# A change to a kernel

A Trainium2 kernel in Tile for eight cores. Each change is traced through the code before it is run; then its result is given, and at the end why.

## The inputs

From the reference program:

~~~python
kernel_name = 'mk_perceiver_d1_seqx_r8_b615aa'
~~~

The reference program's inputs, by name, type and shape, before any split over the cores:

~~~text
x: bfloat16 [32, 32, 128]
ctx_1024: bfloat16 [32, 257, 128]
L0_xattn_wq: bfloat16 [128, 128]
L0_xattn_bq: bfloat16 [128]
L0_xattn_wk: bfloat16 [128, 128]
L0_xattn_bk: bfloat16 [128]
L0_xattn_wv: bfloat16 [128, 128]
L0_xattn_bv: bfloat16 [128]
L0_xattn_wo: bfloat16 [128, 128]
L0_xattn_bo: bfloat16 [128]
L0_attn_WA: bfloat16 [128, 128]
L0_attn_WB: bfloat16 [128, 128]
L0_attn_WAf: bfloat16 [128, 128]
L0_attn_WBf: bfloat16 [128, 128]
L0_attn_w1: bfloat16 [1, 128]
L0_attn_w2: bfloat16 [1, 128]
L0_attn_b: bfloat16 [1]
L0_attn_Wc: bfloat16 [1, 128]
L0_ffn_gate_kernel: bfloat16 [128, 8]
L0_ffn_w0: bfloat16 [8, 128, 512]
L0_ffn_w1: bfloat16 [8, 128, 512]
L0_ffn_wo: bfloat16 [8, 512, 128]
~~~

## The kernel

This version passes the check below. Lines that stand in the diff are not repeated here, as marked.

~~~python
import numpy as np
import ml_dtypes
# ... lines 3 to 94 stand in the diff
            nc.sync.dma_start(out=w0s[:, e, :], in_=ins["L0_ffn_w0"][e, :, :].rearrange("e d f -> d e f"))
# ... lines 96 to 349 stand in the diff
~~~

## The check

Each version is built for the chip and then run in the instruction-level simulator with its race detector on. The run must end, and the outputs must be finite and agree with the reference within bounds. A version can fail by a data race, a semaphore race, a deadlock, NaN or inf, wrong values, a read of memory that it has not written, or a refusal by the build. The simulator fills memory that was never written with NaN and refuses most reads of bytes that still belong to an earlier tile. Tile gives a tile its slot at its first write; tiles of one tag take their slots in the order in which the code first writes them, while other ready work may be reordered; a deadlock over slots is found when the kernel is built. The race detector takes semaphore waits and drains, with what follows from them, as order. Queue order serves between TensorE's matmuls and transposes, except in the row-tile case below; on another engine it does not order a compute instruction's write after an earlier compute instruction's read, whatever the distance. It also counts as data races, when nothing orders them, two engines on one PSUM bank and 32-partition quadrant, reads included; two matmuls from different row tiles of one tiling mode into one bank and quadrant; and two Pool instructions in which different Q7 cores both read or both write the same 16 partitions, the cores being counted from each operand's start partition. A wait on an engine's compute instruction covers its earlier compute instructions. Most reads of SBUF or PSUM bytes last written under another tensor's name are refused, padding included.

## Change 1, to the kernel above

~~~diff
--- before.py
+++ after.py
@@ -3,92 +3,103 @@
 import concourse.bass as bass
 import concourse.tile as tile
 from concourse import mybir
+from concourse.masks import make_identity
 from concourse.kernels.custom_comms.mesh import tile_mesh_allgather_device
 BF = mybir.dt.bfloat16
 F32 = mybir.dt.float32
+I32 = mybir.dt.int32
 ACT = mybir.ActivationFunctionType
 ALU = mybir.AluOpType
 AX = mybir.AxisListType
 ET = mybir.EngineType
+RSQRT_SEED = 0x5F3759DF
+DEN_LO, DEN_HI = 1e-20, 1e20
 def input_shard_spec():
     ax = ("core_a", "core_b", "hbm")
     return {"x": (ax, None, None), "ctx_1024": (ax, None, None)}
 def _consts():
     p = np.arange(128)[:, None]
-    c = np.arange(128)[None, :]
-    ident = (p == c) * 1.0
-    neg = -ident
-    m16 = np.repeat((p // 8 == np.arange(16)[None, :]) * 1.0, 32, axis=1)
-    m4 = np.repeat(((p % 32) // 8 == np.arange(4)[None, :]) * 1.0, 32, axis=1)
-    mbj = np.zeros((128, 4, 4, 4))
-    for b in range(4):
-        for j in range(4):
-            mbj[32 * j:32 * j + 32, b, b, j] = 1.0
-    mbj = mbj.reshape(128, 64)
-    mvb = (p == np.arange(16)[None, :]) * 1.0
-    h4m = (p // 32 == np.arange(4)[None, :]) * 1.0
+    m4s = ((p % 32) // 8 == np.arange(4)[None, :]) * 8.0 ** -0.5
+    hm = (p // 32 == np.arange(32)[None, :]) * 1.0
     sel = (p % 32 == np.arange(32)[None, :]) * 1.0
+    c = np.arange(16)[None, :]
+    mvb = (p == 32 * (c // 4) + c % 4) * 1.0
     t = p % 32
-    negmid = -ident * ((t >= 1) & (t <= 30))
-    e0 = (t == 0) * 1.0
-    e31 = (t == 31) * 1.0
-    parts = dict(ident=ident, neg=neg, m16=m16, m4=m4, mbj=mbj, mvb=mvb, h4m=h4m, sel=sel,
-                 negmid=negmid, e0=e0, e31=e31)
+    negmid = -0.5 * (p == np.arange(64)[None, :]) * ((t >= 1) & (t <= 30))
+    parts = dict(m4s=m4s, hm=hm, sel=sel, mvb=mvb, negmid=negmid)
     off, cols, o = {}, [], 0
     for k, v in parts.items():
         off[k] = (o, o + v.shape[1])
         o += v.shape[1]
         cols.append(v)
-    tab = np.concatenate(cols, axis=1)
-    if tab.shape[1] % 2:
-        tab = np.concatenate([tab, np.zeros((128, 1))], axis=1)
-    return tab.astype(ml_dtypes.bfloat16), off
+    return np.concatenate(cols, axis=1).astype(ml_dtypes.bfloat16), off
 def kernel(tc, ins, outs):
     nc = tc.nc
     tab_np, off = _consts()
     NT = tab_np.shape[1]
     tab_d = nc.inline_tensor(tab_np, name="ctab")
     x_d, ctx_d, out_d = ins["x"], ins["ctx_1024"], outs[0]
+    uid = [0]
     def col(name):
         return ins[name][:].rearrange("(p o) -> p o", o=1)
     with tc.sbuf_pool(name="sb", bufs=1) as sb, tc.psum_pool(name="big", bufs=2) as pbig, \
             tc.psum_pool(name="sm", bufs=2) as psm, tc.psum_pool(name="pv", bufs=2) as ppv, \
             nc.allow_low_precision("bf16 working tiles"):
         def T(shape, dt=BF, name=None):
-            return sb.tile(shape, dt, name=name)
+            uid[0] += 1
+            return sb.tile(shape, dt, name=f"{name}_{uid[0]}")
+        def SM(shape, dt=F32, name=None):
+            uid[0] += 1
+            return psm.tile(shape, dt, name=f"{name}_{uid[0]}", tag="sm")
+        def BIG(shape, name):
+            uid[0] += 1
+            return pbig.tile(shape, F32, name=f"{name}_{uid[0]}", tag="big")
+        def PVT(shape, name, dt=F32):
+            uid[0] += 1
+            return ppv.tile(shape, dt, name=f"{name}_{uid[0]}", tag="pv")
         tab = T([128, NT], name="tab")
         xb = T([128, 128], name="xb")
-        ctxs = T([128, 4, 256], name="ctxs")
+        xg = T([64, 2, 128], name="xg")
+        ctxs = [T([128, 2, 256], name=f"ctxs{g}") for g in range(2)]
         codd = T([4, 128], name="codd")
         wq = T([128, 128], name="wq"); wk = T([128, 128], name="wk")
         wv = T([128, 128], name="wv"); wo = T([128, 128], name="wo")
         WB = T([128, 128], name="WB"); WBf = T([128, 128], name="WBf")
         bq = T([128, 1], name="bq"); bk = T([128, 1], name="bk"); bv = T([128, 1], name="bv")
         w1c = T([128, 1], name="w1c"); w2c = T([128, 1], name="w2c")
-        w1b = T([128, 128], name="w1b"); w2b = T([128, 128], name="w2b")
-        bob = T([128, 128], name="bob"); bb = T([128, 1], name="bb")
+        Wedge = T([64, 128], name="Wedge")
+        bob = T([64, 128], name="bob"); bb = T([64, 1], name="bb")
         gk = T([128, 8], name="gk")
         w0s = T([128, 8, 512], name="w0s"); w1s = T([128, 8, 512], name="w1s")
         wos = T([128, 8, 4, 128], name="wos")
+        ident = T([128, 128], name="ident")
+        identf = T([128, 128], F32, name="identf")
+        def ctx_src(g):
+            return ctx_d[2 * g:2 * g + 2, 0:256, :].rearrange("b (p r) d -> p b (r d)", r=2)
         nc.sync.dma_start(out=xb[:], in_=x_d[:, :, :].rearrange("b t d -> (b t) d"))
-        nc.sync.dma_start(out=ctxs[:], in_=ctx_d[:, 0:256, :].rearrange("b (p r) d -> p b (r d)", r=2))
+        nc.scalar.dma_start(out=ctxs[0][:], in_=ctx_src(0))
+        nc.sync.dma_start(out=wk[:], in_=ins["L0_xattn_wk"][:, :])
+        nc.scalar.dma_start(out=wq[:], in_=ins["L0_xattn_wq"][:, :])
+        nc.sync.dma_start(out=ctxs[1][:], in_=ctx_src(1))
         nc.scalar.dma_start(out=tab[:], in_=tab_d[:, :])
-        nc.scalar.dma_start(out=wk[:], in_=ins["L0_xattn_wk"][:, :])
-        nc.sync.dma_start(out=wq[:], in_=ins["L0_xattn_wq"][:, :])
-        nc.gpsimd.dma_start(out=codd[:], in_=ctx_d[:, 256, :])
+        nc.sync.dma_start(out=wv[:], in_=ins["L0_xattn_wv"][:, :])
+        nc.scalar.dma_start(out=wo[:], in_=ins["L0_xattn_wo"][:, :])
         nc.gpsimd.dma_start(out=bk[:], in_=col("L0_xattn_bk"))
         nc.gpsimd.dma_start(out=bq[:], in_=col("L0_xattn_bq"))
-        nc.scalar.dma_start(out=wv[:], in_=ins["L0_xattn_wv"][:, :])
-        nc.sync.dma_start(out=wo[:], in_=ins["L0_xattn_wo"][:, :])
+        nc.gpsimd.dma_start(out=codd[:], in_=ctx_d[:, 256, :])
         nc.sync.dma_start(out=WB[:], in_=ins["L0_attn_WB"][:, :])
         nc.sync.dma_start(out=WBf[:], in_=ins["L0_attn_WBf"][:, :])
+        make_identity(nc, ident[:])
+        nc.gpsimd.memset(Wedge[:], 0.0)
+        nc.gpsimd.dma_start(out=xg[:], in_=x_d[:, :, :].rearrange("(g b) t d -> (b t) g d", g=2))
+        nc.gpsimd.dma_start(out=bob[:], in_=ins["L0_xattn_bo"][:].partition_broadcast(64))
         nc.gpsimd.dma_start(out=bv[:], in_=col("L0_xattn_bv"))
-        nc.gpsimd.dma_start(out=bob[:], in_=ins["L0_xattn_bo"][:].partition_broadcast(128))
+        nc.gpsimd.dma_start(out=bb[:], in_=ins["L0_attn_b"][:].partition_broadcast(64))
+        for s in range(2):
+            nc.gpsimd.dma_start(out=Wedge[32 * s:32 * s + 1, :], in_=ins["L0_attn_w1"][:, :])
+            nc.gpsimd.dma_start(out=Wedge[32 * s + 31:32 * s + 32, :], in_=ins["L0_attn_w2"][:, :])
         nc.sync.dma_start(out=w1c[:], in_=ins["L0_attn_w1"][0, :].rearrange("(p o) -> p o", o=1))
         nc.sync.dma_start(out=w2c[:], in_=ins["L0_attn_w2"][0, :].rearrange("(p o) -> p o", o=1))
-        nc.gpsimd.dma_start(out=w1b[:], in_=ins["L0_attn_w1"][0, :].partition_broadcast(128))
-        nc.gpsimd.dma_start(out=w2b[:], in_=ins["L0_attn_w2"][0, :].partition_broadcast(128))
-        nc.gpsimd.dma_start(out=bb[:], in_=ins["L0_attn_b"][:].partition_broadcast(128))
         nc.sync.dma_start(out=gk[:], in_=ins["L0_ffn_gate_kernel"][:, :])
         for h in range(2):
             e = slice(4 * h, 4 * h + 4)
@@ -96,254 +107,375 @@
             nc.sync.dma_start(out=w1s[:, e, :], in_=ins["L0_ffn_w1"][e, :, :].rearrange("e d f -> d e f"))
             nc.sync.dma_start(out=wos[:, e, :, :].rearrange("p e c d -> p e (c d)"),
                               in_=ins["L0_ffn_wo"][e, :, :].rearrange("e (p c) d -> p e (c d)", c=4))
-        def cst(k):
+        def cst(k, n=128):
             a, b = off[k]
-            return tab[:, a:b]
-        ident, neg = cst("ident"), cst("neg")
-        neg2 = neg.unsqueeze(1).to_broadcast([128, 2, 128])
+            return tab[0:n, a:b]
         xn = T([128, 128], name="xn"); xnT = T([128, 128], name="xnT")
-        xbo = T([128, 128], F32, name="xbo")
+        xbo = T([64, 2, 128], F32, name="xbo")
         wT = T([128, 4, 128], name="wT")
         WBT = T([128, 129], name="WBT"); WBfT = T([128, 129], name="WBfT")
-        ctxT = T([128, 4, 257], name="ctxT")
-        KT = T([128, 4, 257], name="KT")
-        Va = T([128, 4, 2, 4, 33], name="Va")
+        ctxT = [T([128, 2, 256], name=f"ctxT{g}") for g in range(2)]
+        coT = T([128, 4], name="coT")
+        KT = [T([128, 2, 256], name=f"KT{g}") for g in range(2)]
+        Ko = T([128, 4], name="Ko")
+        Va = [T([128, 2, 2, 4, 33], name=f"Va{g}") for g in range(2)]
         VB = T([128, 4, 4, 33], name="VB")
-        crep = T([128, 128], name="crep")
-        Kodd = T([128, 4, 128], name="Kodd")
-        qT = T([128, 4, 32], name="qT")
-        Qe = T([128, 4, 16, 32], name="Qe")
-        Q4 = T([128, 4, 4, 32], name="Q4")
-        mx = T([128, 128], name="mx")
-        P = T([128, 4, 4, 2, 128], name="P")
-        Podd = T([128, 128], name="Podd")
-        Wedge = T([128, 128], name="Wedge")
-        Ua = T([128, 129], name="Ua")
-        nc.gpsimd.memset(Va[:], 1.0)
-        nc.gpsimd.memset(crep[:], 0.0)
-        nc.gpsimd.memset(Kodd[:], 0.0)
-        nc.gpsimd.memset(mx[:], 0.0)
-        nc.gpsimd.memset(Ua[:], 0.0)
+        Kodd = T([128, 4, 32], name="Kodd")
+        Q4 = T([128, 2, 4, 2, 32], name="Q4")
+        ones = T([128, 1], name="ones")
+        mine = T([64, 2, 128], name="mine")
+        safe = T([128, 2, 8], name="safe")
+        Ua = [T([128, 65], name=f"Ua{g}") for g in range(2)]
         warm = T([128, 1], F32, name="warm")
         nc.vector.memset(warm[:], 0.0)
         nc.scalar.activation(warm[:], warm[:], ACT.Exp)
-        def ln_stats(xin, nm):
-            st = T([128, 6], F32, name="st" + nm)
-            mv = T([128, 2], F32, name="mv" + nm)
-            rs = T([128, 1], F32, name="rs" + nm)
+        for g in range(2):
+            nc.gpsimd.memset(Va[g][:, :, :, :, 32], 1.0)
+            nc.gpsimd.memset(Ua[g][:], 0.0)
+        nc.gpsimd.memset(ones[:], 1.0)
+        def ln(xin, out, n):
+            st = T([n, 6], F32, name="st")
+            mv = T([n, 2], F32, name="mv")
             nc.vector.bn_stats(st[:], xin)
             nc.vector.bn_aggr(mv[:], st[:])
-            nc.scalar.activation(rs[:], mv[:, 1:2], ACT.Ln, bias=1e-5)
-            nc.scalar.activation(rs[:], rs[:], ACT.Exp, scale=-0.5)
-            return mv, rs
+            ve = T([n, 1], F32, name="ve"); y = T([n, 1], F32, name="y"); t = T([n, 1], F32, name="t")
+            nc.vector.tensor_scalar(ve[:], mv[:, 1:2], 1e-5, None, ALU.add)
+            nc.vector.tensor_scalar(y[:].bitcast(I32), ve[:].bitcast(I32), 1, None, ALU.logical_shift_right)
+            nc.vector.tensor_scalar(y[:].bitcast(I32), y[:].bitcast(I32), -1, RSQRT_SEED, ALU.mult, ALU.add)
+            for _ in range(2):
+                nc.vector.tensor_scalar(t[:], ve[:], y[:], y[:], ALU.mult, ALU.mult)
+                nc.vector.tensor_scalar(t[:], t[:], -0.5, 1.5, ALU.mult, ALU.add)
+                nc.vector.tensor_tensor(y[:], y[:], t[:], ALU.mult)
+            nc.vector.tensor_scalar(out, xin, mv[:, 0:1], y[:, 0:1], ALU.subtract, ALU.mult)
         with tc.manual_schedule(engines={ET.PE}):
-            mv, rs = ln_stats(xb[:], "1")
-            nc.vector.tensor_scalar(xn[:], xb[:], mv[:, 0:1], rs[:, 0:1], ALU.subtract, ALU.mult)
-            wps = psm.tile([128, 4, 128], BF, name="wps", tag="sm")
-            cps = pbig.tile([128, 8, 128], BF, name="cps", tag="big")
-            cop = psm.tile([128, 4], BF, name="cop", tag="sm")
-            for b in range(4):
-                for r in range(2):
-                    nc.tensor.transpose(cps[:, b * 2 + r, :], ctxs[:, b, r * 128:(r + 1) * 128], ident)
-            nc.tensor.transpose(cop[:], codd[:], tab[0:4, 0:4])
+            wps = PVT([128, 6 * 128 + 4], "wps", BF)
+            prj = PVT([128, 512], "prj")
+            X0 = BIG([128, 2, 512], "X0")
+            cps0 = X0[:, 0, 0:256].bitcast(BF)
+            k0 = X0[:, 1, :]
             for i, w in enumerate((wk, wq)):
-                nc.tensor.transpose(wps[:, i, :], w[:], ident)
-            nc.vector.tensor_copy(wT[:, 0:2, :], wps[:, 0:2, :])
-            nc.vector.tensor_copy(ctxT[:, 0:2, 0:256].rearrange("p b (r k) -> p b r k", r=2),
-                                  cps[:, 0:4, :].rearrange("p (b r) k -> p b r k", r=2))
-            nc.scalar.activation(ctxT[:, 2:4, 0:256].rearrange("p b (r k) -> p b r k", r=2),
-                                 cps[:, 4:8, :].rearrange("p (b r) k -> p b r k", r=2), ACT.Copy)
-            nc.vector.tensor_copy(ctxT[:, :, 256], cop[:])
-            xps = ppv.tile([128, 128], BF, name="xps", tag="pv")
-            nc.tensor.transpose(xps[:], xn[:], ident)
+                nc.tensor.transpose(wps[:, i * 128:(i + 1) * 128], w[:], ident[:])
+            nc.vector.tensor_copy(wT[:, 0:2, :].rearrange("p a b -> p (a b)"), wps[:, 0:256])
+            ln(xb[:], xn[:], 128)
+            def ctx_tr(g, dst):
+                for b in range(2):
+                    for r in range(2):
+                        nc.tensor.transpose(dst[:, (b * 2 + r) * 128:(b * 2 + r + 1) * 128],
+                                            ctxs[g][:, b, r * 128:(r + 1) * 128], ident[:])
+            ctx_tr(0, cps0)
+            nc.scalar.activation(ctxT[0][:, 0, :], cps0[:, 0:256], ACT.Copy)
+            nc.vector.tensor_copy(ctxT[0][:, 1, :], cps0[:, 256:512])
+            xps = SM([128, 128], BF, "xps")
+            nc.tensor.transpose(xps[:], xn[:], ident[:])
             nc.vector.tensor_copy(xnT[:], xps[:])
-            kps = pbig.tile([128, 2, 512], F32, name="kps", tag="big")
-            kop = ppv.tile([128, 4], F32, name="kop", tag="pv")
-            for h in range(2):
-                nc.tensor.matmul(kps[:, h, :].rearrange("p (b k) -> p b k", b=2), lhsT=wT[:, 0, :],
-                                 rhs=ctxT[:, 2 * h:2 * h + 2, 0:256])
-            nc.tensor.matmul(kop[:], lhsT=wT[:, 0, :], rhs=ctxT[:, :, 256])
-            nc.scalar.activation(KT[:, :, 0:256], kps[:].rearrange("p h (b k) -> p (h b) k", b=2), ACT.Identity, bias=bk[:])
-            nc.scalar.activation(KT[:, :, 256], kop[:], ACT.Identity, bias=bk[:])
-            qps = psm.tile([128, 128], F32, name="qps", tag="sm")
-            nc.tensor.matmul(qps[:], lhsT=wT[:, 1, :], rhs=xnT[:])
-            nc.vector.tensor_scalar(qT[:].rearrange("p b q -> p (b q)"), qps[:], bq[:], float(8 ** -0.5), ALU.add, ALU.mult)
-            m16 = cst("m16").rearrange("p (h q) -> p h q", h=16)
-            for b in range(4):
-                nc.vector.tensor_tensor(Qe[:, b, :, :], qT[:, b, :].unsqueeze(1).to_broadcast([128, 16, 32]), m16, ALU.mult)
-            m4 = cst("m4").rearrange("p (h q) -> p h q", h=4)
-            for b in range(4):
-                nc.gpsimd.tensor_tensor(Q4[:, b, :, :], qT[:, b, :].unsqueeze(1).to_broadcast([128, 4, 32]), m4, ALU.mult)
-            nc.gpsimd.tensor_tensor(Kodd[:, :, 0:16], KT[:, :, 256].unsqueeze(2).to_broadcast([128, 4, 16]),
-                                    cst("mbj").rearrange("p (b x) -> p b x", b=4), ALU.mult)
-            wps2 = ppv.tile([128, 4, 128], BF, name="wps2", tag="pv")
+            nc.tensor.matmul(k0, lhsT=wT[:, 0, :], rhs=ctxT[0][:].rearrange("p b k -> p (b k)"))
+            nc.scalar.activation(KT[0][:, 0, :], k0[:, 0:256], ACT.Identity, bias=bk[:])
+            nc.vector.tensor_scalar(KT[0][:, 1, :], k0[:, 256:512], bk[:, 0:1], None, ALU.add)
+            nc.tensor.matmul(prj[:, 0:128], lhsT=wT[:, 1, :], rhs=xnT[:])
+            m4s = cst("m4s").unsqueeze(2)
+            for g in range(2):
+                nc.vector.scalar_tensor_tensor(
+                    Q4[:, g, :, :, :].rearrange("p h b q -> p h (b q)"),
+                    prj[:, 64 * g:64 * g + 64].unsqueeze(1).to_broadcast([128, 4, 64]),
+                    bq[:, 0:1], m4s.to_broadcast([128, 4, 64]), ALU.add, ALU.mult)
             for i, w in enumerate((wv, wo, WB, WBf)):
-                nc.tensor.transpose(wps2[:, i, :], w[:], ident)
-            nc.vector.tensor_copy(wT[:, 2:4, :], wps2[:, 0:2, :])
-            nc.vector.tensor_copy(WBT[:, 0:128], wps2[:, 2, :])
-            nc.vector.tensor_copy(WBfT[:, 0:128], wps2[:, 3, :])
-            vps = pbig.tile([128, 8, 128], F32, name="vps", tag="big")
-            for b in range(4):
-                for r in range(2):
-                    nc.tensor.matmul(vps[:, b * 2 + r, :], lhsT=ctxT[:, b, r * 128:(r + 1) * 128], rhs=wT[:, 2, :])
-            for h in range(2):
-                nc.scalar.activation(Va[:, 2 * h:2 * h + 2, :, :, 0:32].rearrange("p b r j d -> p (b r) j d"),
-                                     vps[:, 4 * h:4 * h + 4, :].rearrange("p x (j d) -> p x j d", j=4), ACT.Copy)
-            nc.gpsimd.tensor_copy(crep[:, 0:16].rearrange("p (b j) -> p b j", b=4),
-                                  ctxT[:, :, 256].unsqueeze(2).to_broadcast([128, 4, 4]))
-            vop = psm.tile([128, 128], F32, name="vop", tag="sm")
-            nc.tensor.matmul(vop[:], lhsT=crep[:], rhs=wT[:, 2, :])
-            mvb = cst("mvb").rearrange("p (b j) -> p b j", b=4)
-            for b in range(4):
-                nc.vector.tensor_tensor(VB[:, b, :, 0:32], vop[:].rearrange("p (j d) -> p j d", j=4),
-                                        mvb[:, b, :].unsqueeze(2).to_broadcast([128, 4, 32]), ALU.mult)
-            nc.gpsimd.tensor_copy(VB[:, :, :, 32], mvb)
-            gps = psm.tile([128, 2], F32, name="gps", tag="sm")
-            nc.tensor.matmul(gps[:, 0:1], lhsT=WB[:], rhs=w1c[:])
-            nc.tensor.matmul(gps[:, 1:2], lhsT=WBf[:], rhs=w2c[:])
-            nc.vector.tensor_copy(WBT[:, 128:129], gps[:, 0:1])
-            nc.vector.tensor_copy(WBfT[:, 128:129], gps[:, 1:2])
-            nc.gpsimd.tensor_tensor(xbo[:], xb[:], bob[:], ALU.add)
-            e0 = T([128, 2], F32, name="e0")
-            nc.gpsimd.tensor_copy(e0[:], tab[:, off["e0"][0]:off["e0"][0] + 2])
-            nc.gpsimd.tensor_scalar(w1b[:], w1b[:], e0[:, 0:1], None, ALU.mult)
-            nc.gpsimd.tensor_scalar(w2b[:], w2b[:], e0[:, 1:2], None, ALU.mult)
-            nc.gpsimd.tensor_tensor(Wedge[:], w1b[:], w2b[:], ALU.add)
-            PV = [ppv.tile([128, 2, 4, 33], F32, name=f"PV{i}", tag="pv") for i in range(2)]
-            def scoresA(u):
+                nc.tensor.transpose(wps[:, (i + 2) * 128:(i + 3) * 128], w[:], ident[:])
+            nc.vector.tensor_copy(wT[:, 2:4, :].rearrange("p a b -> p (a b)"), wps[:, 256:512])
+            nc.vector.tensor_scalar(WBT[:, 0:128], wps[:, 512:640], 0.5, None, ALU.mult)
+            nc.vector.tensor_scalar(WBfT[:, 0:128], wps[:, 640:768], 0.5, None, ALU.mult)
+            P = T([128, 4, 4, 2, 128], name="P")
+            Podd = T([128, 128], name="Podd")
+            def q4(b, j):
+                return Q4[32 * j:32 * j + 32, b // 2, :, b % 2, :]
+            def scores(u):
                 b, jp = u // 2, u % 2
-                A = pbig.tile([128, 2, 512], F32, name="A", tag="big")
-                for j2 in range(2):
-                    j = jp * 2 + j2
-                    nc.tensor.matmul(A[:, j2, 0:257], lhsT=Qe[:, b, 4 * j:4 * j + 4, :], rhs=KT[:, b, :])
-                nc.vector.tensor_reduce(mx[:, 4 * b + 2 * jp:4 * b + 2 * jp + 2], A[:, :, 0:257], AX.X, ALU.max)
-            def scoresS(u):
-                b, jp = u // 2, u % 2
-                S = psm.tile([128, 2, 2, 128], F32, name="S", tag="sm")
+                S = BIG([128, 2, 512], "S")
                 for c in range(2):
-                    nc.tensor.matmul(S[:, :, c, :], lhsT=KT[:, b, c * 128:(c + 1) * 128],
-                                     rhs=Qe[:, b, 8 * jp:8 * jp + 8, :].rearrange("p (j h) q -> p j (h q)", j=2),
-                                     start=(c == 0), stop=False, skip_group_check=True)
-                for j2 in range(2):
-                    k = 4 * b + 2 * jp + j2
-                    nc.tensor.matmul(S[:, j2, :, :], lhsT=mx[:, k:k + 1].to_broadcast([128, 128]), rhs=neg2,
-                                     start=False, stop=(j2 == 1), skip_group_check=True)
-                nc.scalar.activation(P[:, b, 2 * jp:2 * jp + 2, :, :], S[:], ACT.Exp)
-            def pv(u):
+                    for j2 in range(2):
+                        j = 2 * jp + j2
+                        nc.tensor.matmul(S[:, j2, c * 128:(c + 1) * 128],
+                                         lhsT=KT[b // 2][32 * j:32 * j + 32, b % 2, c * 128:(c + 1) * 128], rhs=q4(b, j),
+                                         start=(c == 0), stop=(c == 1), skip_group_check=True)
+                nc.scalar.activation(P[:, b, 2 * jp:2 * jp + 2, :, :].rearrange("p j c x -> p j (c x)"), S[:, :, 0:256], ACT.Exp)
+            def pv(u, PV):
                 b, jp = u // 2, u % 2
                 for j2 in range(2):
                     j = jp * 2 + j2
                     for c in range(2):
-                        nc.tensor.matmul(PV[b // 2][:, b % 2, j, :], lhsT=P[:, b, j, c, :], rhs=Va[:, b, c, j, :],
+                        nc.tensor.matmul(PV[:, b % 2, j, :], lhsT=P[:, b, j, c, :], rhs=Va[b // 2][:, b % 2, c, j, :],
                                          start=(u % 4 == 0 and j2 == 0 and c == 0), stop=False, skip_group_check=True)
-            scoresA(0)
-            scoresA(1)
-            for u in range(8):
-                if u + 2 < 8:
-                    scoresA(u + 2)
-                scoresS(u)
-                if u >= 2:
-                    pv(u - 2)
-            So = psm.tile([128, 128], F32, name="So", tag="sm")
-            for b in range(4):
-                nc.tensor.matmul(So[:], lhsT=Kodd[:, b, :], rhs=Q4[:, b, :, :].rearrange("p h q -> p (h q)"), start=(b == 0), stop=False)
-            nc.tensor.matmul(So[:], lhsT=mx[:], rhs=neg, start=False, stop=True)
-            nc.scalar.activation(Podd[:], So[:], ACT.Exp)
-            pv(6)
-            pv(7)
-            for b in range(4):
-                nc.tensor.matmul(PV[b // 2][:, b % 2, :, :], lhsT=Podd[:], rhs=VB[:, b, :, :],
-                                 start=False, stop=(b % 2 == 1), skip_group_check=True)
-            rec = T([128, 16], F32, name="rec")
-            rm = T([128, 16, 4], F32, name="rm")
-            ctxm = T([128, 4, 128], name="ctxm")
-            h4m = cst("h4m").unsqueeze(1)
-            for i in range(2):
-                nc.vector.reciprocal(rec[:, 8 * i:8 * i + 8], PV[i][:, :, :, 32].rearrange("p b j -> p (b j)"))
-                nc.vector.tensor_tensor(rm[:, 8 * i:8 * i + 8, :], rec[:, 8 * i:8 * i + 8].unsqueeze(2).to_broadcast([128, 8, 4]),
-                                        h4m.to_broadcast([128, 8, 4]), ALU.mult)
-                nc.vector.tensor_tensor(ctxm[:, 2 * i:2 * i + 2, :].rearrange("p b (j h d) -> p (b j) h d", j=4, h=4),
-                                        PV[i][:, :, :, 0:32].rearrange("p b j (h d) -> p (b j) h d", h=4),
-                                        rm[:, 8 * i:8 * i + 8, :].unsqueeze(3).to_broadcast([128, 8, 4, 8]), ALU.mult)
-            cTp = psm.tile([128, 4, 32], F32, name="cTp", tag="sm")
-            for b in range(4):
-                nc.tensor.matmul(cTp[:, b, :], lhsT=ctxm[:, b, :], rhs=cst("sel"))
-            cT = T([128, 128], name="cT")
-            nc.vector.tensor_copy(cT[:], cTp[:].rearrange("p b q -> p (b q)"))
-            ao = psm.tile([128, 128], F32, name="ao", tag="sm")
-            nc.tensor.matmul(ao[:], lhsT=bv[:, 0:1].to_broadcast([128, 128]), rhs=wT[:, 3, :], start=True, stop=False)
-            nc.tensor.matmul(ao[:], lhsT=cT[:], rhs=wT[:, 3, :], start=False, stop=True)
-            x1 = T([128, 128], F32, name="x1")
-            nc.vector.tensor_tensor(x1[:], ao[:], xbo[:], ALU.add)
-            mv, rs = ln_stats(x1[:], "2")
-            u2 = T([128, 128], name="u2")
-            nc.vector.tensor_scalar(u2[:], x1[:], mv[:, 0:1], rs[:, 0:1], ALU.subtract, ALU.mult)
-            ups = ppv.tile([128, 128], BF, name="ups", tag="pv")
-            nc.tensor.transpose(ups[:], u2[:], ident)
-            Uv = Ua[:, 0:128].rearrange("p (b t) -> p b t", b=4)
-            nc.vector.tensor_copy(Uv[:, :, 1:32], ups[:].rearrange("p (b t) -> p b t", b=4)[:, :, 1:32])
-            junk = T([128, 128], name="junk")
-            edge = T([128, 1], F32, name="edge")
-            nc.vector.scalar_tensor_tensor(junk[:], u2[:], 1.0, Wedge[:], ALU.mult, ALU.mult, accum_out=edge[:])
-            eh = T([128, 1], F32, name="eh")
-            nc.vector.tensor_scalar(eh[:], edge[:], bb[:], 0.5, ALU.add, ALU.mult)
-            zps = psm.tile([128, 129], F32, name="zps", tag="sm")
-            nc.tensor.matmul(zps[:, 0:128], lhsT=cst("negmid"), rhs=u2[:], start=True, stop=False, skip_group_check=True)
-            nc.tensor.matmul(zps[:], lhsT=Ua[:, 0:128], rhs=WBT[:], start=False, stop=False, skip_group_check=True)
-            nc.tensor.matmul(zps[:], lhsT=Ua[:, 1:129], rhs=WBfT[:], start=False, stop=True, skip_group_check=True)
-            x1u = T([128, 128], F32, name="x1u")
-            nc.gpsimd.tensor_tensor(x1u[:], x1[:], u2[:], ALU.add)
-            gam = T([128, 1], F32, name="gam")
-            nc.scalar.activation(gam[:], zps[:, 128:129], ACT.Tanh, bias=eh[:], scale=0.5)
-            nc.vector.tensor_scalar(gam[:], gam[:], 1.0, 0.5, ALU.add, ALU.mult)
-            x2 = T([128, 128], F32, name="x2")
-            nc.vector.scalar_tensor_tensor(x2[:], zps[:, 0:128], gam[:, 0:1], x1u[:], ALU.mult, ALU.add)
-            mv, rs = ln_stats(x2[:], "3")
-            u3 = T([128, 128], name="u3")
-            nc.vector.tensor_scalar(u3[:], x2[:], mv[:, 0:1], rs[:, 0:1], ALU.subtract, ALU.mult)
-            u3p = ppv.tile([128, 128], BF, name="u3p", tag="pv")
-            nc.tensor.transpose(u3p[:], u3[:], ident)
-            u3T = T([128, 128], name="u3T")
-            nc.vector.tensor_copy(u3T[:], u3p[:])
-            lg = psm.tile([128, 8], F32, name="lg", tag="sm")
-            nc.tensor.matmul(lg[:], lhsT=u3T[:], rhs=gk[:])
-            top = T([128, 8], F32, name="top")
-            lgs = T([128, 8], F32, name="lgs")
-            nc.vector.tensor_copy(lgs[:], lg[:])
-            nc.vector.max(top[:], lgs[:])
-            ns = T([128, 1], F32, name="ns")
-            nc.vector.tensor_scalar(ns[:], top[:, 0:1], top[:, 1:2], -0.5, ALU.add, ALU.mult)
-            th = T([128, 8], F32, name="th")
-            nc.scalar.activation(th[:], lgs[:], ACT.Tanh, bias=ns[:], scale=1.0)
-            msk = T([128, 8], F32, name="msk")
-            nc.vector.tensor_scalar(msk[:], lgs[:], top[:, 1:2], 0.5, ALU.is_ge, ALU.mult)
-            g = T([128, 8], F32, name="g")
-            nc.vector.scalar_tensor_tensor(g[:], th[:], 1.0, msk[:], ALU.add, ALU.mult)
-            accs = [x2]
-            hT = [T([128, 4, 128], name=f"hT{i}") for i in range(2)]
-            sl = [T([128, 4, 128], name=f"sl{i}") for i in range(2)]
-            def up(e):
-                H = pbig.tile([128, 2, 4, 128], F32, name="H", tag="big")
-                w0v = w0s[:, e, :].rearrange("p (m c) -> p c m", c=4)
-                w1v = w1s[:, e, :].rearrange("p (m c) -> p c m", c=4)
-                for c in range(4):
-                    nc.tensor.matmul(H[:, 0, c, :], lhsT=w0v[:, c, :], rhs=u3T[:])
-                for c in range(4):
-                    nc.tensor.matmul(H[:, 1, c, :], lhsT=w1v[:, c, :], rhs=u3T[:])
-                nc.scalar.activation(sl[e % 2][:], H[:, 0, :, :], ACT.Silu)
-                nc.vector.tensor_tensor(hT[e % 2][:], H[:, 1, :, :], sl[e % 2][:], ALU.mult)
-            def down(e):
-                y = psm.tile([128, 128], F32, name="y", tag="sm")
-                for c in range(4):
-                    nc.tensor.matmul(y[:], lhsT=hT[e % 2][:, c, :], rhs=wos[:, e, c, :], start=(c == 0), stop=(c == 3))
-                acc = T([128, 128], F32 if e < 7 else BF, name=f"acc{e}")
-                nc.vector.scalar_tensor_tensor(acc[:], y[:], g[:, e:e + 1], accs[-1][:], ALU.mult, ALU.add)
-                accs.append(acc)
-            up(0)
-            for e in range(8):
-                if e + 1 < 8:
-                    up(e + 1)
-                down(e)
-        every = T([128, 8, 128], name="every")
-        tile_mesh_allgather_device(tc, every[:], accs[-1][:], "R p f -> S p R f", replica_groups=[list(range(8))])
-        nc.sync.dma_start(out=out_d[:, :, :].rearrange("(r b) t d -> (b t) r d", r=8), in_=every[:])
+            def pv_odd(g, PV):
+                for b in range(2):
+                    nc.tensor.matmul(PV[:, b, :, :], lhsT=Podd[:], rhs=VB[:, 2 * g + b, :, :],
+                                     start=False, stop=(b == 1), skip_group_check=True)
+            def vproj(g, ps, eng):
+                for b in range(2):
+                    for r in range(2):
+                        nc.tensor.matmul(ps[:, b * 2 + r, :], lhsT=ctxT[g][:, b, r * 128:(r + 1) * 128], rhs=wT[:, 2, :])
+                nc.vector.tensor_copy(Va[g][:, :, :, :, 0:32].rearrange("p b r j d -> p (b r) j d"),
+                                      ps[:].rearrange("p x (j d) -> p x j d", j=4))
+            scores(0)
+            scores(1)
+            vproj(0, SM([128, 4, 128], name="v0"), None)
+            cps1 = SM([128, 512], BF, "cps1")
+            ctx_tr(1, cps1)
+            nc.vector.tensor_copy(ctxT[1][:].rearrange("p b k -> p (b k)"), cps1[:])
+            pv0 = None
+            k1 = SM([128, 512], name="k1")
+            nc.tensor.matmul(k1[:], lhsT=wT[:, 0, :], rhs=ctxT[1][:].rearrange("p b k -> p (b k)"))
+            nc.vector.tensor_scalar(KT[1][:].rearrange("p b k -> p (b k)"), k1[:], bk[:, 0:1], None, ALU.add)
+            nc.tensor.transpose(wps[:, 768:772], codd[:], ident[0:4, 0:4])
+            nc.vector.tensor_copy(coT[:], wps[:, 768:772])
+            nc.tensor.matmul(prj[:, 256:260], lhsT=wT[:, 0, :], rhs=coT[:])
+            nc.vector.tensor_scalar(Ko[:], prj[:, 256:260], bk[:, 0:1], None, ALU.add)
+            nc.gpsimd.tensor_tensor(Kodd[:], Ko[:].unsqueeze(2).to_broadcast([128, 4, 32]),
+                                    cst("hm").unsqueeze(1).to_broadcast([128, 4, 32]), ALU.mult)
+            crep = T([128, 128], name="crep")
+            nc.gpsimd.tensor_copy(crep[:].rearrange("p (b r) -> p b r", b=4), coT[:].unsqueeze(2).to_broadcast([128, 4, 32]))
+            nc.tensor.matmul(prj[:, 128:256], lhsT=crep[:], rhs=wT[:, 2, :])
+            mvb = cst("mvb").rearrange("p (b j) -> p b j", b=4)
+            nc.vector.tensor_tensor(VB[:, :, :, 0:32], prj[:, 128:256].rearrange("p (j d) -> p j d", j=4).unsqueeze(1).to_broadcast([128, 4, 4, 32]),
+                                    mvb.unsqueeze(3).to_broadcast([128, 4, 4, 32]), ALU.mult)
+            nc.gpsimd.tensor_copy(VB[:, :, :, 32], mvb)
+            nc.tensor.matmul(prj[:, 260:261], lhsT=WB[:], rhs=w1c[:])
+            nc.tensor.matmul(prj[:, 261:262], lhsT=WBf[:], rhs=w2c[:])
+            nc.vector.tensor_copy(WBT[:, 128:129], prj[:, 260:261])
+            nc.vector.tensor_copy(WBfT[:, 128:129], prj[:, 261:262])
+            nc.gpsimd.tensor_tensor(xbo[:], xg[:], bob[:].unsqueeze(1).to_broadcast([64, 2, 128]), ALU.add)
+            def odd_scores(mxo=None):
+                So = SM([128, 128], name="So")
+                for b in range(4):
+                    nc.tensor.matmul(So[32 * b:32 * b + 32, :], lhsT=Kodd[:, b, :], rhs=Q4[:, b // 2, :, b % 2, :],
+                                     start=True, stop=mxo is None, skip_group_check=True)
+                if mxo is not None:
+                    nc.tensor.matmul(So[:], lhsT=mxo[0][:].rearrange("p b j -> p (b j)"), rhs=mxo[1][:],
+                                     start=False, stop=True, skip_group_check=True)
+                nc.scalar.activation(Podd[:], So[:], ACT.Exp)
+            def chain(g, PV, st, check):
+                dsl = PV[:, :, :, 32].rearrange("p b j -> p (b j)")
+                rec = T([128, 8], F32, name="rec")
+                rm = T([128, 8, 4], F32, name="rm")
+                ctxm = T([128, 2, 128], name="ctxm")
+                nc.vector.reciprocal(rec[:], dsl)
+                nc.vector.tensor_tensor(rm[:], rec[:].unsqueeze(2).to_broadcast([128, 8, 4]),
+                                        tab[:, off["hm"][0]:off["hm"][0] + 4].unsqueeze(1).to_broadcast([128, 8, 4]), ALU.mult)
+                nc.vector.tensor_tensor(ctxm[:].rearrange("p b (j h d) -> p (b j) h d", j=4, h=4),
+                                        PV[:, :, :, 0:32].rearrange("p b j (h d) -> p (b j) h d", h=4),
+                                        rm[:].unsqueeze(3).to_broadcast([128, 8, 4, 8]), ALU.mult)
+                if check:
+                    s1 = T([128, 8], F32, name="s1")
+                    nc.vector.tensor_scalar(s1[:], dsl, DEN_LO, None, ALU.is_ge)
+                    nc.vector.scalar_tensor_tensor(safe[:, g, :], dsl, DEN_HI, s1[:], ALU.is_le, ALU.mult)
+                yield
+                cTp = SM([128, 2, 32], name="cTp")
+                for b in range(2):
+                    nc.tensor.matmul(cTp[:, b, :], lhsT=ctxm[:, b, :], rhs=cst("sel"))
+                cT = T([128, 64], name="cT")
+                nc.vector.tensor_copy(cT[:], cTp[:].rearrange("p b q -> p (b q)"))
+                ao = SM([64, 128], name="ao")
+                nc.tensor.matmul(ao[:], lhsT=bv[:, 0:1].to_broadcast([128, 64]), rhs=wT[:, 3, :], start=True, stop=False)
+                yield
+                nc.tensor.matmul(ao[:], lhsT=cT[:], rhs=wT[:, 3, :], start=False, stop=True)
+                x1 = T([64, 128], F32, name="x1")
+                nc.vector.tensor_tensor(x1[:], ao[:], xbo[:, g, :], ALU.add)
+                u2 = T([64, 128], name="u2")
+                ln(x1[:], u2[:], 64)
+                yield
+                ups = SM([128, 64], BF, name="ups")
+                nc.tensor.transpose(ups[:], u2[:], ident[0:64, 0:64])
+                nc.vector.tensor_copy(Ua[g][:, 0:64].rearrange("p (b t) -> p b t", b=2)[:, :, 1:32],
+                                      ups[:].rearrange("p (b t) -> p b t", b=2)[:, :, 1:32])
+                zps = SM([64, 129], name="zps")
+                nc.tensor.matmul(zps[:, 0:128], lhsT=cst("negmid", 64), rhs=u2[:], start=True, stop=False, skip_group_check=True)
+                junk = T([64, 128], name="junk")
+                edge = T([64, 1], F32, name="edge"); eh = T([64, 1], F32, name="eh")
+                nc.vector.scalar_tensor_tensor(junk[:], u2[:], 1.0, Wedge[:], ALU.mult, ALU.mult, accum_out=edge[:])
+                nc.vector.tensor_scalar(eh[:], edge[:], bb[:], 0.5, ALU.add, ALU.mult)
+                x1u = T([64, 128], F32, name="x1u")
+                nc.gpsimd.tensor_tensor(x1u[:], x1[:], u2[:], ALU.add)
+                yield
+                nc.tensor.matmul(zps[:], lhsT=Ua[g][:, 0:64], rhs=WBT[:], start=False, stop=False, skip_group_check=True)
+                nc.tensor.matmul(zps[:], lhsT=Ua[g][:, 1:65], rhs=WBfT[:], start=False, stop=True, skip_group_check=True)
+                gam = T([64, 1], F32, name="gam")
+                nc.scalar.activation(gam[:], zps[:, 128:129], ACT.Tanh, bias=eh[:], scale=0.5)
+                zx = T([64, 128], F32, name="zx")
+                nc.vector.tensor_tensor(zx[:], zps[:, 0:128], x1u[:], ALU.add)
+                x2 = T([64, 128], F32, name="x2")
+                nc.vector.scalar_tensor_tensor(x2[:], zps[:, 0:128], gam[:, 0:1], zx[:], ALU.mult, ALU.add)
+                u3 = T([64, 128], name="u3")
+                ln(x2[:], u3[:], 64)
+                yield
+                u3p = SM([128, 64], BF, name="u3p")
+                nc.tensor.transpose(u3p[:], u3[:], ident[0:64, 0:64])
+                u3T = T([128, 64], name="u3T")
+                nc.vector.tensor_copy(u3T[:], u3p[:])
+                lg = SM([64, 8], name="lg")
+                nc.tensor.matmul(lg[:], lhsT=u3T[:], rhs=gk[:])
+                lgs = T([64, 8], F32, name="lgs"); top = T([64, 8], F32, name="top")
+                ns = T([64, 1], F32, name="ns"); th = T([64, 8], F32, name="th")
+                msk = T([64, 8], F32, name="msk"); gt = T([64, 8], name="gt")
+                nc.vector.tensor_copy(lgs[:], lg[:])
+                nc.vector.max(top[:], lgs[:])
+                nc.vector.tensor_scalar(ns[:], top[:, 0:1], top[:, 1:2], -0.5, ALU.add, ALU.mult)
+                nc.scalar.activation(th[:], lgs[:], ACT.Tanh, bias=ns[:], scale=1.0)
+                nc.vector.tensor_scalar(msk[:], lgs[:], top[:, 1:2], 0.5, ALU.is_ge, ALU.mult)
+                nc.vector.scalar_tensor_tensor(gt[:], th[:], 1.0, msk[:], ALU.add, ALU.mult)
+                st.update(x2=x2, u3T=u3T, gt=gt)
+                yield
+            def moe(g, st):
+                u3T, x2, gt = st["u3T"], st["x2"], st["gt"]
+                H, sl = {}, {}
+                yT = PVT([128, 64], "yT")
+                u3g = T([128, 8, 64], name="u3g")
+                def up1(p):
+                    H[p] = BIG([128, 2, 2, 4, 64], "H")
+                    for i in range(2):
+                        w = w0s[:, 2 * p + i, :].rearrange("p (m c) -> p c m", c=4)
+                        for c in range(4):
+                            nc.tensor.matmul(H[p][:, 0, i, c, :], lhsT=w[:, c, :], rhs=u3T[:])
+                    sl[p] = T([128, 2, 4, 64], name="sl")
+                    nc.scalar.activation(sl[p][:], H[p][:, 0], ACT.Silu)
+                def up2(p):
+                    for i in range(2):
+                        w = w1s[:, 2 * p + i, :].rearrange("p (m c) -> p c m", c=4)
+                        for c in range(4):
+                            nc.tensor.matmul(H[p][:, 1, i, c, :], lhsT=w[:, c, :], rhs=u3g[:, 2 * p + i, :])
+                    hT = T([128, 2, 4, 64], name="hT")
+                    nc.vector.tensor_tensor(hT[:], H[p][:, 1], sl[p][:], ALU.mult)
+                    sl[p] = hT
+                def down(p):
+                    for i in range(2):
+                        for c in range(4):
+                            nc.tensor.matmul(yT[:], lhsT=wos[:, 2 * p + i, c, :], rhs=sl[p][:, i, c, :],
+                                             start=(p == 0 and i == 0 and c == 0), stop=(p == 3 and i == 1 and c == 3))
+                up1(0)
+                up1(1)
+                G = SM([128, 8, 64], name="G")
+                for e in range(8):
+                    nc.tensor.matmul(G[:, e, :], lhsT=gt[:, e:e + 1].to_broadcast([64, 128]), rhs=ident[0:64, 0:64])
+                for h in range(2):
+                    nc.vector.tensor_tensor(u3g[:, 4 * h:4 * h + 4, :], G[:, 4 * h:4 * h + 4, :],
+                                            u3T[:].unsqueeze(1).to_broadcast([128, 4, 64]), ALU.mult)
+                yield
+                up2(0)
+                yield
+                up2(1)
+                up1(2)
+                yield
+                down(0)
+                up2(2)
+                up1(3)
+                yield
+                down(1)
+                up2(3)
+                yield
+                down(2)
+                yield
+                down(3)
+                ys = T([128, 64], name="ys")
+                nc.vector.tensor_copy(ys[:], yT[:])
+                yield
+                yf = SM([64, 128], name="yf")
+                nc.tensor.matmul(yf[:], lhsT=ys[:], rhs=ident[:])
+                nc.vector.tensor_tensor(mine[:, g, :], yf[:], x2[:], ALU.add)
+                yield
+            PV1 = PVT([128, 2, 4, 33], "PV1")
+            PV2 = PVT([128, 2, 4, 33], "PV2")
+            pv(0, PV1)
+            odd_scores()
+            scores(2)
+            pv(1, PV1)
+            scores(3)
+            vproj(1, SM([128, 4, 128], name="v1"), None)
+            pv(2, PV1)
+            scores(4)
+            pv(3, PV1)
+            pv_odd(0, PV1)
+            scores(5)
+            st1, st2 = {}, {}
+            c1 = chain(0, PV1, st1, True)
+            c2 = chain(1, PV2, st2, True)
+            nx = lambda it: next(it, None)
+            nx(c1)
+            pv(4, PV2)
+            scores(6)
+            nx(c1)
+            pv(5, PV2)
+            scores(7)
+            nx(c1)
+            pv(6, PV2)
+            pv(7, PV2)
+            pv_odd(1, PV2)
+            nx(c2)
+            nx(c1)
+            nx(c2)
+            nx(c1)
+            nx(c2)
+            nx(c1)
+            m1 = moe(0, st1)
+            nx(c2)
+            nx(m1)
+            nx(c2)
+            nx(m1)
+            nx(m1)
+            nx(c2)
+            nx(m1)
+            m2 = moe(1, st2)
+            for _ in range(4):
+                nx(m1)
+            for _ in range(9):
+                nx(m2)
+            nx(m1)
+            cnt = SM([1, 16], name="cnt")
+            nc.tensor.matmul(cnt[:], lhsT=ones[:], rhs=safe[:].rearrange("p g x -> p (g x)"))
+            csum = T([1, 1], F32, name="csum"); flag = T([1, 1], I32, name="flag")
+            nc.vector.tensor_reduce(csum[:], cnt[:], AX.X, ALU.add)
+            nc.vector.tensor_scalar(flag[:], csum[:], 2047.5, None, ALU.is_lt)
+        unsafe = nc.values_load(flag[0:1, 0:1], min_val=0, max_val=1)
+        with tc.If(unsafe > 0):
+            with tc.manual_schedule(engines={ET.PE}):
+                neg = T([128, 128], name="neg")
+                nc.vector.tensor_scalar(neg[:], ident[:], -1.0, None, ALU.mult)
+                mx = T([128, 4, 32], name="mx")
+                nc.vector.memset(mx[:], 0.0)
+                mh = T([128, 4, 4], F32, name="mh"); mo = T([128, 4, 4], F32, name="mo")
+                koz = T([128, 4, 4], name="koz")
+                QC = T([128, 4, 4, 32], name="QC")
+                for b in range(4):
+                    nc.vector.tensor_copy(QC[:, b, :, :], Q4[:, b // 2, :, b % 2, :])
+                    for j in range(4):
+                        r = slice(32 * j, 32 * j + 32)
+                        A = SM([128, 256], name="A")
+                        nc.tensor.matmul(A[:], lhsT=QC[r, b, :, :].rearrange("p h q -> p (h q)"), rhs=KT[b // 2][r, b % 2, :])
+                        nc.vector.tensor_reduce(mh[:, b, j:j + 1], A[:], AX.X, ALU.max)
+                        Ao = SM([128, 1], name="Ao")
+                        nc.tensor.matmul(Ao[:], lhsT=QC[r, b, :, :].rearrange("p h q -> p (h q)"), rhs=Ko[r, b:b + 1])
+                        nc.vector.tensor_copy(mo[:, b, j:j + 1], Ao[:])
+                nc.vector.tensor_tensor(mx[:, :, 0:4], mh[:], mo[:], ALU.max)
+                neg2 = neg[:].unsqueeze(1).to_broadcast([128, 2, 128])
+                for b in range(4):
+                    for j in range(4):
+                        r = slice(32 * j, 32 * j + 32)
+                        S = BIG([128, 2, 128], "Sx")
+                        nc.tensor.matmul(S[:], lhsT=mx[:, b, j:j + 1].to_broadcast([128, 128]), rhs=neg2,
+                                         start=True, stop=False, skip_group_check=True)
+                        for c in range(2):
+                            nc.tensor.matmul(S[:, c, :], lhsT=KT[b // 2][r, b % 2, c * 128:(c + 1) * 128], rhs=q4(b, j),
+                                             start=False, stop=(c == 1), skip_group_check=True)
+                        nc.scalar.activation(P[:, b, j, :, :], S[:], ACT.Exp)
+                odd_scores((mx, neg))
+                for g in range(2):
+                    PVx = PVT([128, 2, 4, 33], "PVx")
+                    for u in range(4 * g, 4 * g + 4):
+                        pv(u, PVx)
+                    pv_odd(g, PVx)
+                    stx = {}
+                    for _ in chain(g, PVx, stx, False):
+                        pass
+                    for _ in moe(g, stx):
+                        pass
+        every = T([64, 8, 256], name="every")
+        tile_mesh_allgather_device(tc, every[:], mine[:].rearrange("p g d -> p (g d)"), "R p f -> S p R f",
+                                   replica_groups=[list(range(8))])
+        nc.sync.dma_start(out=out_d[:, :, :].rearrange("(r g b) t d -> (b t) r g d", r=8, g=2),
+                          in_=every[:].rearrange("p r (g d) -> p r g d", g=2))
~~~

### Trace

1. Hunks in order.
   - Imports and `_consts`: new table `m4s, hm, sel, mvb, negmid`, 4+32+32+16+64 = 148 columns.
   - Pools are unchanged (`big`, `sm`, `pv`, two buffers each). Helpers `T/SM/BIG/PVT` give unique names with shared tags `sm`, `big`, `pv`.
   - Loads: `ctxs` split in two; `xg` added; `Wedge` is a memset plus four row DMAs; `ident` is built on chip.
   - `ln` replaces Ln/Exp by a bit-trick rsqrt on VectorE.
   - Scores use 32-row matmuls with no maximum subtracted. `odd_scores` writes 32-partition outputs.
   - `chain` and `moe` are generators over 64-token halves, interleaved by hand.
   - A denominator test gives `flag`, then `tc.If` holds a fallback. The gather is `[64, 8, 256]`.

2. PSUM space. `big` tiles `[128,2,512]` F32 take 4 KiB, two banks, times two = 4 banks. H is 2·2·4·64·4 = 4096 B, the same. `sm` has at most one bank each (G: 8·64·4 = 2048 B), 2 banks. `pv`: wps is 772·2 = 1544 B, PV 264·4 = 1056 B; 2 banks. Total 8 of 8. SBUF is dominated by w0s, w1s and wos at 8 KiB each, far from full.

3. Row tiles in `scores`. Do two row tiles meet in one bank? For u=0, `j = 2 * jp + j2` gives row tile 0 into `S[:, 0, ...]` and row tile 1 into `S[:, 1, ...]`. A row of S is 512 F32 = 2 KiB, so j2 selects the bank. For u=1 the tiles are 2 and 3, for u=7 again 2 and 3. Each bank sees one row tile per S tile, and the slot is rewritten only after the Exp has read it. Accumulation: c=0 has `start`, clearing the bank's bits, and c=1 writes columns 128:256 where bits are clear, so it overwrites. The Trainium skill's PSUM page states exactly that behaviour.

4. `odd_scores`. `So[32 * b:32 * b + 32, :]` with `start=True` four times in one bank: would a later start wipe an earlier group? The PSUM page clears per bank and written quadrant; each b has its own quadrant, with K=128. Rows 32b+r hold head r for r<4 through `hm`; other rows are exp(0)=1, and `mvb` (p == 32b+j) zeroes them in VB. `crep[:, 32b+r]` is coT[:, b], so row 32b+j of `prj[:, 128:256]` is the right value row.

5. PV. Only u%4==0, j2=0, c=0 starts; the other seven heads' columns find clear bits and overwrite, then accumulate. `pv_odd` closes with b==1. PV1 and PV2 have separate banks. VB and Va are complete: column 32 comes from Pool, 0:32 from VectorE, and `vproj(1)` is before `pv(4)`.

6. Slots of `pv` before the fallback: first writes are wps, prj, PV1, PV2, yT(m1), yT(m2). The last wps read is `coT`, before `pv(0)`; the last prj read is the `WBfT` column, before `pv(4)`. PV1's last reads are in chain step 1; yT is first written in `down(0)`, later.

7. Slots of `sm`, with TensorE order fixed as written. xps, v0, cps1, k1, So, v1 are each read at once.
   - c1 step 2: cTp, ao; step 3 finishes ao.
   - c1 step 4: ups, then zps held.
   - c2 step 2: cTp2 takes ups's slot after its copy; ao2 waits for the `cT` copy. The pair is now zps1 and ao2.
   - c1 step 5 ends zps1; c2 step 3 ends ao2; c1 step 6 takes u3p, lg.
   - c2 step 4 holds zps2; G in the first `nx(m1)` takes the other slot; c2 step 5 ends zps2; c2 step 6 takes u3p2, lg2.

   At most two live, and no tile needs a slot whose release lies behind it on TensorE. No cycle.

8. Slots of `big`. X0 in one, S(0) in the other, S(1) after X0's readers. H[0] and H[1] fill both; `up1(2)` stands after `up2(0)`, whose product frees H[0]; `up1(3)` after `up2(1)`. m2 begins when m1 has issued all its ups. This closes too.

9. `ln`: the shift is a raw-bit operation, exact. The multiply by -1 and seed add run in fp32 near 1.6e9, an error of some tens of integer units against a 2^23 mantissa scale; two Newton steps `1.5 - 0.5*ve*y*y` leave about 5e-6. Both pointer scalars `y[:]` are fp32, so the two share a dtype, as the scalar rule wants.

10. Arithmetic of the mixer. WBT, WBfT and negmid carry 0.5, so zps[:, 0:128] = z/2; column 128 is unscaled. x2 = zps·tanh + zps + x1u = z·(1+tanh)/2 + x1u, the old gating. `Wedge` rows 0, 31, 32, 63 match t=0 and t=31; its memset is ordered with the DMAs by Tile on the same tile. `Ua[g]` columns 0, 32, 64 stay zero from the memset. zps mixes K=64 with K=128 at row 0: not two row tiles of one mode.

11. MoE. G[m,e,q] = gt[q,e]; the gate scales the linear branch only, so the sum over experts in yT is right. yf = ys transposed through `ident`. No VectorE instruction here takes two PSUM inputs: `H` with `sl`, `G` with `u3T`, `zps` with `zx`, `yf` with `x2`. Pool touches no PSUM: xbo, x1u, Kodd and crep are SBUF, all starting at partition 0.

12. Fallback. `safe` is 16 columns over 128 partitions; all ones give 2048 against 2047.5, flag 0, branch skipped. If taken, `Sx` puts a 128-row matmul then a 32-row one in a bank: different modes. The unsubtracted Exp needs moderate scores; the input draw is not printed, so overflow cannot be shown.

13. Output. Batch index r·4+g·2+b with b of 2 fits `"(r g b) t d -> (b t) r g d"`; mine's row is (b t). The gather helper's body is not printed, so its handling of 64 partitions stays unseen. `identf` and `koz` are never accessed.

14. Weighing: no fault followed from the printed lines. The riskiest access is the row-tiled score write, closed by `S[:, j2, c * 128:(c + 1) * 128]` with 2 KiB per j2. Residual doubt lies in builder handling of `values_load`, the int32 `tensor_scalar`, and the score range. The forecast is a pass.

Verdict before the run: it passes the check (chance of passing: 72 in 100).

### Result

The version passed the check.

## Why change 1 passed

A near version was refused by the build:

~~~text
AssertionError: scalar_tensor_tensor: in0 lowers to [[512, 128], [32, 2], [0, 4], [1, 32]], which has 3 free dimensions of more than one element; the compiler back end takes at most two besides the partition dimension (contiguous dimensions merge: slice or rearrange the operand so that they do, or issue one scalar_tensor_tensor per outer index) (the compiler back end: "ScalarTensorTensor instruction requires 2D or 3D inputs")
~~~

From that version to this one (the hunks that bear on the fault; 2 others are left out):

~~~diff
--- before.py
+++ after.py
@@ -122,5 +122,5 @@
         VB = T([128, 4, 4, 33], name="VB")
         Kodd = T([128, 4, 32], name="Kodd")
-        Q4 = T([128, 4, 4, 32], name="Q4")
+        Q4 = T([128, 2, 4, 2, 32], name="Q4")
         ones = T([128, 1], name="ones")
         mine = T([64, 2, 128], name="mine")
@@ -173,10 +173,10 @@
             nc.vector.tensor_scalar(KT[0][:, 1, :], k0[:, 256:512], bk[:, 0:1], None, ALU.add)
             nc.tensor.matmul(prj[:, 0:128], lhsT=wT[:, 1, :], rhs=xnT[:])
-            m4s = cst("m4s").unsqueeze(1).unsqueeze(3)
+            m4s = cst("m4s").unsqueeze(2)
             for g in range(2):
                 nc.vector.scalar_tensor_tensor(
-                    Q4[:, 2 * g:2 * g + 2, :, :],
-                    prj[:, 64 * g:64 * g + 64].rearrange("p (b q) -> p b q", b=2).unsqueeze(2).to_broadcast([128, 2, 4, 32]),
-                    bq[:, 0:1], m4s.to_broadcast([128, 2, 4, 32]), ALU.add, ALU.mult)
+                    Q4[:, g, :, :, :].rearrange("p h b q -> p h (b q)"),
+                    prj[:, 64 * g:64 * g + 64].unsqueeze(1).to_broadcast([128, 4, 64]),
+                    bq[:, 0:1], m4s.to_broadcast([128, 4, 64]), ALU.add, ALU.mult)
             for i, w in enumerate((wv, wo, WB, WBf)):
                 nc.tensor.transpose(wps[:, (i + 2) * 128:(i + 3) * 128], w[:], ident[:])
@@ -187,5 +187,5 @@
             Podd = T([128, 128], name="Podd")
             def q4(b, j):
-                return Q4[32 * j:32 * j + 32, b, :, :].rearrange("p h q -> p (h q)")
+                return Q4[32 * j:32 * j + 32, b // 2, :, b % 2, :]
             def scores(u):
                 b, jp = u // 2, u % 2
@@ -244,5 +246,5 @@
                 So = SM([128, 128], name="So")
                 for b in range(4):
-                    nc.tensor.matmul(So[32 * b:32 * b + 32, :], lhsT=Kodd[:, b, :], rhs=Q4[:, b, :, :].rearrange("p h q -> p (h q)"),
+                    nc.tensor.matmul(So[32 * b:32 * b + 32, :], lhsT=Kodd[:, b, :], rhs=Q4[:, b // 2, :, b % 2, :],
                                      start=True, stop=mxo is None, skip_group_check=True)
                 if mxo is not None:
~~~

The tightest spot is the `scalar_tensor_tensor` that fills Q4. By the near version's message, the compiler back end takes at most two free dimensions of more than one element in this instruction. That rule comes from the message.

The refused version stored Q4 as `[128, 4, 4, 32]` and read `prj[:, 64 * g:64 * g + 64]` split into b and q, with a broadcast h between them. The message prints that operand as `[32, 2], [0, 4], [1, 32]`. The zero step stops b and q from merging, so three dimensions remain.

Here `Q4 = T([128, 2, 4, 2, 32], name="Q4")` places h outside b. The input becomes `prj[:, 64 * g:64 * g + 64].unsqueeze(1).to_broadcast([128, 4, 64])`, with free dimensions of 4 (step 0) and 64 (step 1). `m4s.to_broadcast([128, 4, 64])` also has two, and the output slice is contiguous.

Readers follow the new order: `q4` returns `Q4[32 * j:32 * j + 32, b // 2, :, b % 2, :]`, and `odd_scores` uses the same indices, so each matmul still sees 4 by 32 queries of batch b. The near version stopped at this assertion. Whether its other altered lines would have been refused is not run.

On a chip. No chip run of this version is shown, and a pass in the simulator leaves that open.

The trace in hindsight. The forecast was right. Step 2 is false in one detail: `w0s`, `w1s` and `wos` do not dominate SBUF, since `P` is also 8 KiB and the `sl` and `hT` tiles add 8 KiB in each of four `moe` calls; its conclusion that the space suffices holds. Steps 4 and 5 say head where the code has a 32-wide block `j` of four heads; their conclusions stand.

Nothing in the trace counted the free dimensions of the Q4 instruction. Of VectorE and Pool operands, step 11 tested only start partitions and PSUM, and step 14's "builder handling" names only `values_load` and the int32 `tensor_scalar`, so the place where the near version broke stayed unexamined. Steps 3, 7 and 8 hold on a recount: 2 KiB per `j2`, at most two live `sm` tiles, eight steps of `m1` before `m2` starts.

Step 13 rested on the unprinted gather helper. The result settles the builder doubts on `values_load` and the int32 `tensor_scalar`. It does not settle the score range: denominators outside the bounds of `safe` send the work to the `tc.If` body, and whether that body executed is not shown.

To carry over. When a change fuses per-batch work into one `scalar_tensor_tensor` with broadcasts, count the free dimensions of each operand after merging; a zero-step dimension between two others keeps them apart. If the output layout is reordered to cure this, follow the new indices through every reader.
